# A change to a kernel

A Trainium2 kernel in Tile for eight cores. Each change is traced through the code before it is run; then its result is given, and at the end why.

## The inputs

From the reference program:

~~~python
kernel_name = 'mk_xattn_ffn_d1_seqx_r4_626ebd'
~~~

The reference program's inputs, by name, type and shape, before any split over the cores:

~~~text
x: bfloat16 [2, 512, 512]
ctx_512: bfloat16 [2, 1024, 128]
L0_xattn_Wq: bfloat16 [2048, 512]
L0_xattn_w_kc_q: bfloat16 [16, 128, 384]
L0_xattn_w_kc_kv: bfloat16 [16, 128, 128]
L0_xattn_W_qr: bfloat16 [16, 384, 64]
L0_xattn_W_kr: bfloat16 [16, 128, 64]
L0_xattn_Wo: bfloat16 [512, 2048]
L0_ffn_gate_w: bfloat16 [2048, 512]
L0_ffn_gate_b: bfloat16 [2048]
L0_ffn_val_w: bfloat16 [2048, 512]
L0_ffn_val_b: bfloat16 [2048]
L0_ffn_out_w: bfloat16 [512, 2048]
L0_ffn_out_b: bfloat16 [512]
~~~

## The kernel

This version passes the check below. Parts that the changes do not touch are left out, as marked.

~~~python
import ml_dtypes
import numpy as np
import concourse.bass as bass
import concourse.tile as tile
from concourse import mybir
from concourse.libnrt import PhysicalAddress, logical_to_physical_core_id
from concourse.kernels.custom_comms.operand import get_peer_info
BF = mybir.dt.bfloat16
F8 = mybir.dt.float8e4
F32 = mybir.dt.float32
OP = mybir.AluOpType
AF = mybir.ActivationFunctionType
AX = mybir.AxisListType
ET = mybir.EngineType
HS = ("core_b", "hbm")
ALL = ("core_a", "core_b", "hbm")
ZLO = 1e-20
ZHI = 1e30
GE = (ET.PE, ET.DVE, ET.Activation, ET.Pool, ET.SP)
MAGIC = 12582912.0
GROUP = [list(range(8))]
def input_shard_spec():
# ... lines 23 to 35 left out
def _q_tables():
    inv = (1.0 / 10000.0 ** (np.arange(0, 384, 2, dtype=np.float32) / np.float32(384))).astype(np.float32)
    f = np.arange(512, dtype=np.float32)[:, None] * inv[None, :]
    sin = np.repeat(np.sin(f), 2, axis=-1).T
    cos = np.repeat(np.cos(f), 2, axis=-1).T
    sp = np.concatenate([sin[192:], -sin[:192]], axis=0)
    t = np.stack([cos.reshape(3, 128, 512), sp.reshape(3, 128, 512)])
    return np.ascontiguousarray(t.transpose(2, 1, 0, 3)).astype(ml_dtypes.bfloat16)
def _kv_tables():
    inv = (1.0 / 10000.0 ** (np.arange(0, 128, 2, dtype=np.float32) / np.float32(128))).astype(np.float32)
    f = np.arange(1024, dtype=np.float32)[:, None] * inv[None, :]
    sin = np.repeat(np.sin(f), 2, axis=-1)
    cos = np.repeat(np.cos(f), 2, axis=-1)
    sg = np.concatenate([-sin[:, :64], sin[:, 64:]], axis=1)
    t = np.stack([cos, sg]).reshape(2, 128, 8, 128)
    return np.ascontiguousarray(t.transpose(1, 0, 2, 3)).astype(ml_dtypes.bfloat16)
def _route(arm, r):
    lg = arm.logical - arm.logical % 8 + r
    pa = PhysicalAddress.from_phys(logical_to_physical_core_id(lg, arm.node_id_4), node_id=arm.node_id_4)
    return get_peer_info(arm.pa, pa)
def _some_engines(mask, n, start):
    bits = [i for i in range(16) if mask >> i & 1]
    return sum(1 << bits[(start + k) % len(bits)] for k in range(n))
def kernel(tc: tile.TileContext, ins: dict, outs: list) -> None:
    nc = tc.nc
    V, A, T, G, SP = nc.vector, nc.scalar, nc.tensor, nc.gpsimd, nc.sync
# ... lines 62 to 65 left out
    with (
        tc.tile_pool(name="w", bufs=1) as W,
        tc.tile_pool(name="work", bufs=2) as K,
        tc.tile_pool(name="ptp", bufs=4) as PTP,
        tc.tile_pool(name="ps_s", bufs=3, space=bass.MemoryType.PSUM) as PS,
        tc.tile_pool(name="ps_a", bufs=1, space=bass.MemoryType.PSUM) as PA,
        tc.tile_pool(name="ps_c", bufs=3, space=bass.MemoryType.PSUM) as PC,
        tc.manual_schedule(engines={ET.PE, ET.DVE, ET.Activation, ET.SP, ET.Pool}),
    ):
        xt = W.tile([128, 4, 512], BF, name="xt", tag="e6")
        xr = ins["x"][0, :, :].rearrange("(t p) d -> p t d", p=128)
        ident = W.tile([128, 128], BF, name="ident")
        wq = W.tile([128, 4, 512], BF, name="wq", tag="e7")
        wqs = ins["L0_xattn_Wq"][:, :].rearrange("(h p) d -> p h d", p=128)
        wqr = W.tile([128, 4, 3, 64], BF, name="wqr")
        wkr = W.tile([128, 4, 64], BF, name="wkr")
        wkcq = W.tile([128, 4, 384], BF, name="wkcq")
        wkcqs = ins["L0_xattn_w_kc_q"][:, :, :].rearrange("h k q -> k h q")
        ctx = W.tile([128, 8, 128], BF, name="ctx")
        kvtab = W.tile([128, 2, 8, 128], BF, name="kvtab_s", tag="e8")
        qtab = W.tile([128, 3, 2, 512], BF, name="qtab_s", tag="e1")
        SP.dma_start(out=xt[:, 0, :], in_=xr[:, 0, :])
        A.dma_start(out=xt[:, 1, :], in_=xr[:, 1, :])
        SP.dma_start(out=wq[:, 0, :], in_=wqs[:, 0, :])
        A.dma_start(out=ident[:], in_=ident_d[:])
        SP.dma_start(out=xt[:, 2, :], in_=xr[:, 2, :])
        A.dma_start(out=xt[:, 3, :], in_=xr[:, 3, :])
# ... lines 93 to 101 left out
        wgv = W.tile([128, 2, 2, 512], BF, name="wgv", tag="e2")
        for i, n in enumerate(("L0_ffn_gate_w", "L0_ffn_val_w")):
            SP.dma_start(out=wgv[:, i, :, :], in_=ins[n][:, :].rearrange("(j p) d -> p j d", p=128))
        wout = W.tile([128, 4, 256], BF, name="wout")
        SP.dma_start(out=wout[:], in_=ins["L0_ffn_out_w"][:, :].rearrange("(o p) h -> p o h", p=128))
        wkv = W.tile([128, 4, 128], BF, name="wkv")
        SP.dma_start(out=wkv[:], in_=ins["L0_xattn_w_kc_kv"][:, :, :].rearrange("h k d -> k h d"))
        wo = W.tile([128, 4, 512], BF, name="wo")
# ... lines 110 to 112 left out
        xown = W.tile([128, 512], BF, name="xown")
        SP.dma_start(out=xown[:], in_=ins["x"][0, bass.ds(grp * 128, 128), :])
        gbr = W.tile([2, 2048], BF, name="gbr")
        vb = W.tile([128, 2048], BF, name="vb")
        ob = W.tile([128, 512], BF, name="ob")
# ... lines 118 to 120 left out
        negh = W.tile([128, 4], F32, name="negh")
        V.memset(negh[:], -0.5)
        onesf = W.tile([128, 128], F32, name="onesf")
        V.memset(onesf[:], 1.0)
        c128 = W.tile([128, 1], F32, name="c128")
        V.memset(c128[:], 128.0)
        wz = W.tile([128, 512], BF, name="wz")
        V.memset(wz[:], 0.0)
        kvr = W.tile([128, 8, 136], BF, name="kvr")
        G.memset(kvr[:, :, 128:129], 1.0)
        dum = W.tile([128, 1], F32, name="dum")
        A.activation(out=dum[:], in_=negh[:, 0:1], func=AF.Exp)
        def psc(dt=F32):
            return PC.tile([128, 512] if dt == F32 else [128, 1024], dt, tag="c", name="psc")
        def warm(n, m=512, pool=None):
            if pool is None:
                wp = PA.tile([128, 512], F32, tag="av", name="wp")
            else:
                wp = PS.tile([128, 512], F32, tag="sc", name="wp")
            for _ in range(n):
                T.matmul(wp[:, 0:m], lhsT=wz[:, 0:128], rhs=wz[:, 0:m], start=True, stop=True)
        def a4(ap, a=4):
            return ap.rearrange("p (a b) -> p a b", a=a)
        def ecopy(eng, dst, srct):
            if eng is A:
                A.copy(out=dst, in_=srct)
            else:
                V.tensor_copy(out=dst, in_=srct)
        wqc = W.tile([128, 4, 512], BF, name="wqc", tag="e5")
        wqm = W.tile([128, 4], F32, name="wqm")
        wqT = W.tile([128, 4, 512], BF, name="wqT")
        wqrT = W.tile([128, 2, 448], BF, name="wqrT")
        wkrT = W.tile([128, 2, 128], BF, name="wkrT")
        wfold = W.tile([128, 4, 6, 128], BF, name="wfold")
        woT = W.tile([128, 4, 512], BF, name="woT")
        vo = W.tile([128, 4, 512], BF, name="vo")
        starts = [0, 128, 256, 192, 320, 64]
        def wq_tr(h, eng=None):
            pt = psc(BF)
            for d in range(4):
                T.transpose(pt[:, d * 128 : (d + 1) * 128], wqc[:, h, d * 128 : (d + 1) * 128], ident[:])
            if eng is V:
                V.tensor_copy(out=wqT[:, :, h * 128 : (h + 1) * 128], in_=a4(pt[:, 0:512]))
            else:
                A.copy(out=wqT[:, :, h * 128 : (h + 1) * 128], in_=a4(pt[:, 0:512]))
        def rope_tr(p, eng):
            pt = psc(BF)
            for c in range(3):
                for j in range(2):
                    T.transpose(
                        pt[64 * j : 64 * j + 64, c * 128 : (c + 1) * 128], wqr[:, 2 * p + j, c, :], ident[:]
                    )
            T.transpose(
                pt[:, 384:512], wkr[:, 2 * p : 2 * p + 2, :].rearrange("p h r -> p (h r)"), ident[:]
            )
            ecopy(eng, wqrT[:, p, 0:384].rearrange("p (a c) -> p c a", c=3), a4(pt[:, 0:384], 3))
            ecopy(eng, wkrT[:, p, :], pt[:, 384:512])
            ecopy(eng, wqrT[:, p, 384:448], wqrT[:, p, 0:64])
        def fold(h, eng):
            lo = 64 * (h % 2)
            for part in range(2):
                pf = psc()
                for c in range(3):
                    s0 = starts[part * 3 + c]
                    T.matmul(
                        pf[:, c * 128 : (c + 1) * 128],
                        lhsT=wqrT[lo : lo + 64, h // 2, s0 : s0 + 128],
                        rhs=wkrT[lo : lo + 64, h // 2, :], start=True, stop=True,
                    )
                dst = wfold[:, h, part * 3 : part * 3 + 3, :]
                if eng is A:
                    A.copy(out=dst, in_=a4(pf[:, 0:384], 3))
                else:
                    V.tensor_copy(out=dst, in_=a4(pf[:, 0:384], 3))
        def vo_tr(h, eng):
            pt = psc(BF)
            for o in range(4):
                T.transpose(pt[:, o * 128 : (o + 1) * 128], wo[:, o, h * 128 : (h + 1) * 128], ident[:])
            ecopy(eng, woT[:, h, :], pt[:, 0:512])
        def vo_mm(h, eng):
            pf = psc()
            T.matmul(pf[:], lhsT=wkv[:, h, :], rhs=woT[:, h, :], start=True, stop=True)
            ecopy(eng, vo[:, h, :], pf[:])
        lnT = W.tile([128, 4, 512], BF, name="lnT", tag="f1")
        qpT = W.tile([128, 4, 512], BF, name="qpT")
        st_q = {}
        def qhk(h):
            pq = psc()
            for d in range(4):
                T.matmul(
                    pq[:], lhsT=wqT[:, d, h * 128 : (h + 1) * 128], rhs=lnT[:, d, :], start=d == 0, stop=d == 3
                )
            qT = K.tile([128, 512], BF, name="qT")
            A.copy(out=qT[:], in_=pq[:])
            st_q["qT"] = qT
            st_q["u"] = K.tile([128, 3, 2, 512], BF, name="u")
        def qbig(h, c):
            pb = psc()
            T.matmul(pb[:], lhsT=wkcq[:, h, c * 128 : (c + 1) * 128], rhs=st_q["qT"][:], start=True, stop=True)
            qb = K.tile([128, 512], BF, name="qb")
            A.copy(out=qb[:], in_=pb[:])
            for k in range(2):
                V.tensor_tensor(out=st_q["u"][:, c, k, :], in0=qb[:], in1=qtab[:, c, k, :], op=OP.mult)
        def qrot(h, cs):
            if 0 in cs:
                st_q["pq2"] = psc()
            pq2 = st_q["pq2"]
            for c in cs:
                for k in range(2):
                    T.matmul(
                        pq2[:], lhsT=wfold[:, h, k * 3 + c, :], rhs=st_q["u"][:, c, k, :],
                        start=k + c == 0, stop=k + c == 3,
                    )
            if 2 in cs:
                V.tensor_tensor(out=qpT[:, h, :], in0=pq2[:], in1=rbc[:], op=OP.mult)
        mv = W.tile([128, 4, 2], F32, name="mv")
        ve = W.tile([128, 4], F32, name="ve")
        rstd = W.tile([128, 4], F32, name="rstd")
        rbc = W.tile([128, 512], F32, name="rbc")
        identf = W.tile([128, 128], F32, name="identf")
        def ln_stats(t):
            st = K.tile([128, 6], F32, name="st")
            V.bn_stats(out=st[:], in_=xt[:, t, :])
            V.bn_aggr(out=mv[:, t, :], in_=st[:])
        def ln_rstd():
            V.tensor_scalar(out=ve[:], in0=mv[:, :, 1], scalar1=1e-5, scalar2=None, op0=OP.add)
            G.tensor_tensor(out=rstd[:], in0=ve[:], in1=negh[:], op=OP.pow)
        def ln_bcast():
            pr = psc()
            for t in range(4):
                T.matmul(
                    pr[:, t * 128 : (t + 1) * 128], lhsT=rstd[:, t : t + 1].broadcast_to([128, 128]), rhs=identf[:],
                    start=True, stop=True,
                )
            A.copy(out=rbc[:], in_=pr[:])
        def x_tr(t):
            pt = psc(BF)
            for d in range(4):
                T.transpose(pt[:, d * 128 : (d + 1) * 128], xt[:, t, d * 128 : (d + 1) * 128], ident[:])
            A.copy(out=lnT[:, :, t * 128 : (t + 1) * 128], in_=a4(pt[:, 0:512]))
        pq0 = PS.tile([128, 512], F32, tag="sc", name="pq0")
        def qhk0(t):
            for d in range(4):
                T.matmul(
                    pq0[:, t * 128 : (t + 1) * 128], lhsT=wqT[:, d, 0:128], rhs=lnT[:, d, t * 128 : (t + 1) * 128],
                    start=d == 0, stop=d == 3,
                )
        ln_stats(0)
        ln_stats(1)
        stw = K.tile([128, 6], F32, name="st")
        mvw = W.tile([128, 2], F32, name="mvw")
        V.bn_stats(out=stw[:], in_=wq[:, 0, :])
        V.bn_aggr(out=mvw[:], in_=stw[:])
        V.tensor_scalar(out=wqc[:, 0, :], in0=wq[:, 0, :], scalar1=mvw[:, 0:1], scalar2=None, op0=OP.subtract)
        V.tensor_copy(out=identf[:], in_=ident[:])
# ... lines 276 to 278 left out
        kt = W.tile([128, 8, 128], BF, name="kt")
        kc = W.tile([128, 8, 128], BF, name="kc")
        G.tensor_tensor(out=kt[:, :, 0:64], in0=ctx[:, :, 64:128], in1=kvtab[:, 1, :, 0:64], op=OP.mult)
        fall = [W.tile([128, 8, 256], BF, name="fall%d" % f) for f in range(2)]
# ... lines 283 to 293 left out
        st_q["qT"] = K.tile([128, 512], BF, name="qT")
        st_q["u"] = K.tile([128, 3, 2, 512], BF, name="u")
        A.copy(out=st_q["qT"][:], in_=pq0[:])
        rope_tr(0, A)
        warm(1)
        V.tensor_tensor(out=kt[:, :, 64:128], in0=ctx[:, :, 0:64], in1=kvtab[:, 1, :, 64:128], op=OP.mult)
        V.tensor_tensor(out=kc[:], in0=ctx[:], in1=kvtab[:, 0, :, :], op=OP.mult)
        qbig(0, 0)
        V.tensor_tensor(out=kvr[:, :, 0:128], in0=kc[:], in1=kt[:], op=OP.add)
        kvrT = W.tile([128, 1024], BF, name="kvrT")
        qbig(0, 1)
        fold(0, A)
        qbig(0, 2)
        ln_bcast()
        pk = psc(BF)
        for b in range(8):
            T.transpose(pk[:, b * 128 : (b + 1) * 128], kvr[:, b, 0:128], ident[:])
        A.copy(out=kvrT[:, 0:512], in_=pk[:, 0:512])
        qrot(0, (0, 1, 2))
        A.copy(out=kvrT[:, 512:1024], in_=pk[:, 512:1024])
        rope_tr(1, A)
        def wq_center(h):
            junk = K.tile([128, 1024], BF, name="junk", tag="ka")
            A.activation(out=junk[:, 0:512], in_=wq[:, h, :], func=AF.Identity, accum_out=wqm[:, h : h + 1])
            eng = V if h == 1 else G
            eng.tensor_scalar(
                out=wqm[:, h : h + 1], in0=wqm[:, h : h + 1], scalar1=1.0 / 512, scalar2=None, op0=OP.mult
            )
            eng.tensor_scalar(
                out=wqc[:, h, :], in0=wq[:, h, :], scalar1=wqm[:, h : h + 1], scalar2=None, op0=OP.subtract
            )
        wq_center(1)
        G.memset(fall[1][:], 0.0)
        wsrc = (wgv[:, 0, :, :], wgv[:, 1, :, :], wout[:, :, :])
        asum = W.tile([128, 3], F32, name="asum")
        hp = W.tile([128, 3], F32, name="hp")
        hn = W.tile([128, 3], F32, name="hn")
        gsc = W.tile([128, 3], F32, name="gsc")
        wgvT = W.tile([128, 2, 4, 256], BF, name="wgvT")
        woutT = W.tile([128, 2, 512], BF, name="woutT")
        wgvA = [W.tile([128, 8, 4, 256], BF, name="wgvA%d" % i) for i in range(2)]
        woutA = W.tile([128, 8, 2, 512], BF, name="woutA")
        def gam_sum(i, eng):
            if eng is A:
                junk = K.tile([128, 1024], BF, name="junk", tag="ka")
                A.activation(
                    out=junk[:], in_=wsrc[i].rearrange("p a b -> p (a b)"), func=AF.Abs,
                    accum_out=asum[:, i : i + 1],
                )
                return
            V.tensor_reduce(
                out=asum[:, i : i + 1], in_=wsrc[i].rearrange("p a b -> p (a b)"), axis=AX.X, op=OP.add,
                apply_absolute_value=True,
            )
        gall = W.tile([16, 8, 3], F32, name="gall")
        def gam_send():
            pg = psc()
            T.matmul(pg[0:16, 0:3], lhsT=onesf[:, 0:16], rhs=asum[:], start=True, stop=True)
            gs = W.tile([16, 3], F32, name="gs")
            V.tensor_copy(out=gs[:], in_=pg[0:16, 0:3])
            with tc.collective(replica_groups=GROUP, shared_outs=[gall[:]], sems=1) as cc:
                inc = cc.remote_dma_broadcast_einops(
                    gall[:], gs[:], remote_sem=cc.sems[0], repeat="R p f -> S p R f"
                )
                cc.wait_inc(cc.sems[0], inc, acquire=[gall[:]])
        def gam_get():
# ... lines 360 to 363 left out
            gam = W.tile([128, 3], F32, name="gam")
# ... lines 365 to 372 left out
        def tern_q(i):
            sf = wsrc[i].rearrange("p a b -> p (a b)")
            lo = K.tile([128, 1024], BF, name="tlo", tag="ka")
            hi = K.tile([128, 1024], BF, name="thi", tag="kc")
            qw = K.tile([128, 1024], BF, name="qw", tag="kb")
            V.tensor_scalar(out=lo[:], in0=sf, scalar1=hn[:, i : i + 1], scalar2=None, op0=OP.is_lt)
            V.tensor_scalar(out=hi[:], in0=sf, scalar1=hp[:, i : i + 1], scalar2=None, op0=OP.is_gt)
            V.tensor_tensor(out=qw[:], in0=hi[:], in1=lo[:], op=OP.subtract)
            st_w[i] = qw
        def tern_t(i):
            qw = st_w[i]
            pt = psc(BF)
            if i < 2:
                for d in range(4):
                    for j in range(2):
                        T.transpose(
                            pt[:, d * 256 + j * 128 : d * 256 + (j + 1) * 128],
                            qw[:, j * 512 + d * 128 : j * 512 + (d + 1) * 128], ident[:],
                        )
                V.tensor_copy(out=wgvT[:, i, :, :].rearrange("p a b -> p (a b)"), in_=pt[:])
            else:
                for j in range(2):
                    for o in range(4):
                        T.transpose(
                            pt[:, j * 512 + o * 128 : j * 512 + (o + 1) * 128],
                            qw[:, o * 256 + j * 128 : o * 256 + (j + 1) * 128], ident[:],
                        )
                V.tensor_copy(out=woutT[:].rearrange("p a b -> p (a b)"), in_=pt[:])
        def gather(dst, srct):
            with tc.collective(replica_groups=GROUP, shared_outs=[dst], sems=1) as cc:
                inc = cc.remote_dma_broadcast_einops(dst, srct, remote_sem=cc.sems[0], repeat="R p f -> S p R f")
                cc.wait_inc(cc.sems[0], inc, acquire=[dst])
        def gather_w(i):
            gather(
                wgvA[i][:].rearrange("p r b c -> p r (b c)"), wgvT[:, i, :, :].rearrange("p b c -> p (b c)")
            )
        def gather_o():
            gather(woutA[:].rearrange("p r a b -> p r (a b)"), woutT[:].rearrange("p a b -> p (a b)"))
        ctxA = W.tile([128, 4, 3, 128], BF, name="ctxA")
        ctxB = W.tile([128, 512], BF, name="ctxB")
        zA = W.tile([128, 3, 4], F32, name="zA")
        st_a = {}
        def S(h, lb):
            sc = PS.tile([128, 512], F32, tag="sc", name="sc")
            T.matmul(sc[:], lhsT=kvrT[:, lb * 128 : (lb + 1) * 128], rhs=qpT[:, h, :], start=True, stop=True)
            pe = PTP.tile([128, 512], BF, name="pe")
            A.activation(out=pe[:], in_=sc[:], func=AF.Exp)
            st_a[lb] = pe
        def AV(h, lb):
            if lb == 0:
                st_a["av"] = PA.tile([128, 4, 256], F32, tag="av", name="av")
            av = st_a["av"]
            for sb in range(4):
                T.matmul(
                    av[:, sb, 0:129], lhsT=st_a[lb][:, sb * 128 : (sb + 1) * 128], rhs=kvr[:, lb, 0:129],
                    start=lb == 0 and sb % 2 == 0, stop=lb == 7 and sb % 2 == 1,
                )
        def norm(h):
            av = st_a["av"]
            rz = K.tile([128, 4], F32, name="rz")
            V.reciprocal(out=rz[:], in_=av[:, :, 128])
            if h == 3:
                guard(av[:, :, 128], 4, "b")
            cn = K.tile([128, 4, 128], BF, name="cn")
            for f in range(2) if h == 3 else [slice(0, 4)]:
                fs = slice(2 * f, 2 * f + 2) if h == 3 else f
                n = 2 if h == 3 else 4
                V.tensor_tensor(
                    out=cn[:, fs, :], in0=av[:, fs, 0:128],
                    in1=rz[:, fs].unsqueeze(2).broadcast_to([128, n, 128]), op=OP.mult,
                )
            if h < 3:
                V.tensor_copy(out=zA[:, h, :], in_=av[:, :, 128])
            st_a["cn"] = cn
        def cn_tr(h):
            pt = psc(BF)
            for sb in range(4):
                T.transpose(pt[:, sb * 128 : (sb + 1) * 128], st_a["cn"][:, sb, :], ident[:])
            V.tensor_copy(out=ctxA[:, :, h, :], in_=a4(pt[:, 0:512]))
        def run(fs):
            for f in fs:
                f[0](*f[1:])
        rcA = W.tile([128, 4, 3, 128], BF, name="rcA")
        rcB = W.tile([128, 4, 128], BF, name="rcB")
        voA = []
        st_c = {}
        w1v = wgvA[1][:].rearrange("p r b c -> p r (b c)")
        wov = woutA[:].rearrange("p r a b -> p r (a b)")
        def open_group():
            voA.extend(W.tile([128, 4, 512], BF, name="voA%d" % g, tag=t) for g, t in enumerate(("e6", "e7", "e5", "e8")))
            st_c["cm"] = tc.collective(
                replica_groups=GROUP, shared_outs=[rcA[:], rcB[:], w1v, wov] + [v[:] for v in voA], sems=5, stream="p"
            )
            st_c["cc"] = st_c["cm"].__enter__()
        def group_send(i, srcf, dstf):
            cc = st_c["cc"]
            for arm in tc.SwitchCoreId([ET.Pool], n=128):
                r = arm.logical % 8
                base = r - r % 4
                trs = []
                for j in range(4):
                    pi = _route(arm, base + j)
                    trs.append(
                        bass.RemoteDMATransfer(
                            dma_engine_mask=_some_engines(pi.peer_dma_mask, 4, 4 * j),
                            srcs=[srcf(j)],
                            dsts=[bass.Dst(dstf(r % 4), rid=pi.peer_routing_id, pnc=pi.peer_pid,
                                           write_sem=cc.sems[i].sem)],
                        )
                    )
                cc.remote_dma_fused(trs)
        def wcast(i, dst, srct):
            cc = st_c["cc"]
            cc.remote_dma_broadcast_einops(dst, srct, remote_sem=cc.sems[3 + i], repeat="R p f -> S p R f")
        def vo_send():
            open_group()
            group_send(
                0, lambda j: vo[:].rearrange("p a b -> p (a b)"), lambda g: voA[g][:].rearrange("p a b -> p (a b)")
            )
        zst = {}
        def guard(z, n, tag):
            c1 = W.tile([128, n], F32, name="zc1" + tag)
            c2 = W.tile([128, n], F32, name="zc2" + tag)
            zcn = W.tile([128, 1], F32, name="zcn" + tag)
            V.tensor_scalar(out=c1[:], in0=z, scalar1=ZLO, scalar2=None, op0=OP.is_ge)
            V.scalar_tensor_tensor(
                out=c2[:], in0=z, scalar=ZHI, in1=c1[:], op0=OP.is_le, op1=OP.mult, accum_out=zcn[:]
            )
            zst[tag] = zcn
        def flag(tag, eng):
            pz = PC.tile([128, 512], F32, tag="c", name="pz")
            T.matmul(pz[0:1, 0:1], lhsT=zst[tag][:], rhs=onesf[:, 0:1], start=True, stop=True)
            zi = W.tile([1, 1], mybir.dt.int32, name="zi" + tag)
            ecopy(eng, zi[:], pz[0:1, 0:1])
            zst[tag] = zi
        def fallback(off, qs, dst, pp):
            def fps(dt=F32):
                return pp[0].tile([128, 512] if dt == F32 else [128, 1024], dt, tag=pp[1], name="fps")
            m2 = K.tile([128, 2], F32, name="m2")
            nm = K.tile([128, 1], F32, name="nm")
            for f in range(2):
                sc = fps()
                T.matmul(sc[:], lhsT=qs, rhs=kvrT[:, 512 * f : 512 * f + 512], start=True, stop=True)
                V.tensor_reduce(out=m2[:, f : f + 1], in_=sc[:], axis=AX.X, op=OP.max)
            V.tensor_reduce(out=nm[:], in_=m2[:], axis=AX.X, op=OP.max)
            V.tensor_scalar(out=nm[:], in0=nm[:], scalar1=-1.0, scalar2=None, op0=OP.mult)
            pf = K.tile([128, 1024], BF, name="pf", tag="ka")
            for f in range(2):
                sc = fps()
                T.matmul(sc[:], lhsT=qs, rhs=kvrT[:, 512 * f : 512 * f + 512], start=True, stop=True)
                A.activation(out=pf[:, 512 * f : 512 * f + 512], in_=sc[:], func=AF.Exp, bias=nm[:])
            pT = fps(BF)
            for lb in range(8):
                T.transpose(pT[:, lb * 128 : (lb + 1) * 128], pf[:, lb * 128 : (lb + 1) * 128], ident[:])
            pfT = K.tile([128, 1024], BF, name="pfT", tag="kb")
            V.tensor_copy(out=pfT[:], in_=pT[:])
            avf = fps()
            for lb in range(8):
                T.matmul(
                    avf[:, 0:129], lhsT=pfT[:, lb * 128 : (lb + 1) * 128], rhs=kvr[:, lb, 0:129],
                    start=lb == 0, stop=lb == 7,
                )
            rzf = K.tile([128, 1], F32, name="rzf")
            V.reciprocal(out=rzf[:], in_=avf[:, 128:129])
            cnf = K.tile([128, 128], BF, name="cnf")
            V.tensor_scalar(out=cnf[:], in0=avf[:, 0:128], scalar1=rzf[:], scalar2=None, op0=OP.mult)
            pc = fps(BF)
            T.transpose(pc[:, 0:128], cnf[:], ident[:])
            V.tensor_copy(out=dst, in_=pc[:, 0:128])
        def redo(tag, full, hs):
            good = nc.values_load(zst[tag][0:1, 0:1], engines=GE, min_val=0, max_val=full)
            with tc.If(good < full):
                with tc.For_i(0, 4, 1) as it:
                    off = it * 128
                    for h in hs:
                        if h == 3:
                            dst = ctxB[:, bass.ds(off, 128)]
                        else:
                            dst = ctxA[:].rearrange("p a b c -> p (a b c)")[:, bass.ds(it * 384 + h * 128, 128)]
                        fallback(off, qpT[:, h, bass.ds(off, 128)], dst, (PS, "sc") if tag == "b" else (PC, "c"))
        def guard_a():
            guard(zA[:].rearrange("p a b -> p (a b)"), 12, "a")
        def send_a():
            redo("a", 1536, (0, 1, 2))
            group_send(
                1, lambda j: ctxA[:, j, :, :].rearrange("p a b -> p (a b)"),
                lambda g: rcA[:, g, :, :].rearrange("p a b -> p (a b)"),
            )
        fills = {
            0: {2: [(wq_tr, 1, V), (wq_center, 2), (gam_sum, 0, V), (gam_sum, 1, V)],
                4: [(fold, 1, V), (gam_sum, 2, A)], 9: [(wq_tr, 2), (gam_send,), (vo_tr, 0, V), (vo_mm, 0, V)]},
            1: {2: [(fold, 2, V), (wq_center, 3)], 4: [(gam_get,), (tern_q, 0)], 6: [(vo_tr, 1, A)], 8: [(tern_t, 0), (gather_w, 0)],
                9: [(wq_tr, 3), (vo_mm, 1, A), (vo_tr, 2, V)]},
            2: {2: [(fold, 3, V), (vo_mm, 2, A), (vo_tr, 3, V)], 3: [(vo_mm, 3, V), (vo_send,)]},
            3: {2: [(guard_a,)], 3: [(flag, "a", V)], 5: [(send_a,), (tern_q, 1)], 6: [(tern_q, 2)],
                9: [(tern_t, 1)]},
        }
        for h in range(4):
            def fill(k):
                run(fills[h].get(k, []))
# ... lines 573 to 610 left out
            AV(h, 7)
            norm(h)
        xs = psc()
        T.matmul(xs[:], lhsT=ident[:], rhs=xown[:], start=True, stop=False)
        flag("b", A)
        def xs_mm(g, h):
            T.matmul(
                xs[:], lhsT=rcA[:, g, h, :] if h < 3 else rcB[:, g, :], rhs=voA[g][:, h, :], start=False,
                stop=g == 3 and h == 3,
            )
        cc = st_c["cc"]
        cc.wait_inc(cc.sems[0], 16, acquire=[v[:] for v in voA])
        cc.wait_inc(cc.sems[1], 16, acquire=[rcA[:]])
        for f in range(2):
            if f == 0:
                for h in range(3):
                    xs_mm(0, h)
            else:
                xs_mm(1, 0)
            pt = PS.tile([128, 1024], BF, tag="sc", name="pt3")
            for k in range(2):
                T.transpose(pt[:, k * 128 : (k + 1) * 128], st_a["cn"][:, 2 * f + k, :], ident[:])
            ecopy((A, V)[f], ctxB[:, 256 * f : 256 * f + 256], pt[:, 0:256])
        redo("b", 512, (3,))
        group_send(2, lambda j: ctxB[:, j * 128 : (j + 1) * 128], lambda g: rcB[:, g, :])
        wcast(0, wgvA[1][:].rearrange("p r b c -> p r (b c)"), wgvT[:, 1, :, :].rearrange("p b c -> p (b c)"))
        for g in range(1, 4):
            for h in range(3):
                if g > 1 or h > 0:
                    xs_mm(g, h)
        tern_t(2)
        wcast(1, woutA[:].rearrange("p r a b -> p r (a b)"), woutT[:].rearrange("p a b -> p (a b)"))
        cc.wait_inc(cc.sems[2], 16, acquire=[rcB[:]])
        for g in range(4):
            xs_mm(g, 3)
        A.activation(out=dum[:], in_=negh[:, 0:1], func=AF.Silu)
        st2 = W.tile([128, 6], F32, name="st2")
        mv2 = W.tile([128, 2], F32, name="mv2")
        V.bn_stats(out=st2[:], in_=xs[:])
        V.bn_aggr(out=mv2[:], in_=st2[:])
        ve2 = W.tile([128, 1], F32, name="ve2")
        rs2 = W.tile([128, 1], F32, name="rs2")
        rl2 = W.tile([128, 1], F32, name="rl2")
        r127 = W.tile([128, 1], F32, name="r127")
        V.tensor_scalar(out=ve2[:], in0=mv2[:, 1:2], scalar1=1e-5, scalar2=None, op0=OP.add)
        G.tensor_tensor(out=rs2[:], in0=ve2[:], in1=negh[:, 0:1], op=OP.pow)
        G.tensor_scalar(out=rl2[:], in0=rs2[:], scalar1=127.0 * 1e5, scalar2=None, op0=OP.mult)
        xc = W.tile([128, 512], F32, name="xc", tag="e5")
        V.tensor_scalar(out=xc[:], in0=xs[:], scalar1=mv2[:, 0:1], scalar2=None, op0=OP.subtract)
        mx = W.tile([128, 1], F32, name="mx")
        V.tensor_reduce(out=mx[:], in_=xc[:], axis=AX.X, op=OP.max, apply_absolute_value=True)
        imx = W.tile([128, 1], F32, name="imx")
        V.reciprocal(out=imx[:], in_=mx[:])
        sx = W.tile([128, 1], F32, name="sx")
        V.tensor_scalar(out=sx[:], in0=imx[:], scalar1=127.0, scalar2=rl2[:], op0=OP.mult, op1=OP.min)
        warm(17)
        xq = W.tile([128, 512], BF, name="xq")
        xq1 = W.tile([128, 512], F32, name="xq1", tag="e4")
        xqT = W.tile([128, 4, 128], BF, name="xqT")
        xb = W.tile([128, 512], F32, name="xb", tag="e8")
        sls = [slice(0, 256), slice(256, 512)]
        for sl in sls:
            V.tensor_scalar(out=xq1[:, sl], in0=xc[:, sl], scalar1=sx[:], scalar2=127.0, op0=OP.mult, op1=OP.min)
        for sl in sls:
            V.tensor_scalar(out=xq1[:, sl], in0=xq1[:, sl], scalar1=-128.0, scalar2=MAGIC, op0=OP.max, op1=OP.add)
        for sl in sls:
            V.tensor_scalar(out=xq[:, sl], in0=xq1[:, sl], scalar1=MAGIC, scalar2=None, op0=OP.subtract)
        gx = W.tile([128, 1], F32, name="gx")
        V.tensor_scalar(out=gx[:], in0=mx[:], scalar1=rs2[:], scalar2=1e-5, op0=OP.mult, op1=OP.max)
        sgv = W.tile([128, 2], F32, name="sgv")
        V.tensor_scalar(out=sgv[:], in0=gsc[:, 0:2], scalar1=gx[:], scalar2=None, op0=OP.mult)
        for f in range(2):
            pt = psc(BF)
            for d in range(2):
                T.transpose(
                    pt[:, d * 128 : (d + 1) * 128], xq[:, f * 256 + d * 128 : f * 256 + (d + 1) * 128], ident[:]
                )
            A.copy(out=xqT[:, 2 * f : 2 * f + 2, :].rearrange("p a b -> p (a b)"), in_=pt[:, 0:256])
        warm(2)
        isg = W.tile([128, 1], F32, name="isg")
        V.reciprocal(out=isg[:], in_=sgv[:, 0:1])
        hl = W.tile([128, 2], BF, name="hl")
        V.tensor_copy(out=hl[:, 0:1], in_=isg[:])
        V.tensor_tensor(out=hl[:, 1:2], in0=isg[:], in1=hl[:, 0:1], op=OP.subtract)
        hlT = W.tile([2, 128], BF, name="hlT")
        hh = W.tile([128, 4, 512], F32, name="hh", tag="e1")
        hm = W.tile([128, 5], F32, name="hm")
        hf = hh[:].rearrange("p a b -> p (a b)")
        x3 = W.tile([128, 512], F32, name="x3", tag="e4")
        A.copy(out=x3[:], in_=xs[:])
        G.tensor_tensor(out=xb[:], in0=x3[:], in1=ob[:], op=OP.add)
        cc.wait_inc(cc.sems[3], 16, acquire=[w1v])
        cc.wait_inc(cc.sems[4], 16, acquire=[wov])
        st_c["cm"].__exit__(None, None, None)
        chunks = ((0, 512), (512, 512), (1024, 512), (1536, 256), (1792, 256))
        def hmax(c):
            c0, w = chunks[c]
            V.tensor_reduce(
                out=hm[:, c : c + 1], in_=hf[:, c0 : c0 + w], axis=AX.X, op=OP.max, apply_absolute_value=True
            )
        for c, (c0, w) in enumerate(chunks):
            cs = slice(c0, c0 + w)
            ga = PS.tile([128, 512], F32, tag="sc", name="ga")
            va = psc()
            def wsl(i, d):
                if w == 512:
                    return wgvA[i][:, 2 * c : 2 * c + 2, d, :]
                return wgvA[i][:, c0 // 256, d, :]
            def val_mm():
                for d in range(4):
                    T.matmul(va[:, 0:w], lhsT=xqT[:, d, :], rhs=wsl(1, d), start=d == 0, stop=d == 3)
            if c < 3:
                val_mm()
            if c == 0:
                ph = psc(BF)
                T.transpose(ph[0:2, 0:128], hl[:], ident[:])
                V.tensor_copy(out=hlT[:], in_=ph[0:2, 0:128])
            for d in range(4):
# ... lines 729 to 732 left out
            g2 = K.tile([128, 512], F32, name="g2", tag="kb")
            v1 = K.tile([128, 512], F32, name="v1", tag="kc")
# ... lines 735 to 742 left out
        mh = W.tile([128, 1], F32, name="mh")
        V.tensor_reduce(out=mh[:], in_=hm[:], axis=AX.X, op=OP.max)
        imh = W.tile([128, 1], F32, name="imh")
        V.reciprocal(out=imh[:], in_=mh[:])
        sh = W.tile([128, 1], F32, name="sh")
        V.tensor_scalar(out=sh[:], in0=imh[:], scalar1=127.0, scalar2=127.0 * 1e5, op0=OP.mult, op1=OP.min)
        warm(13)
        hqT = W.tile([128, 16, 128], BF, name="hqT", tag="f1")
        po = [PA.tile([128, 512], F32, tag="av", name="po2a"), PS.tile([128, 512], F32, tag="sc", name="po2b")]
        q1 = [K.tile([128, 512], F32, name="q1", tag=("ka", "kb", "kb", "kc")[c]) for c in range(4)]
        hq = [K.tile([128, 512], BF, name="hq", tag=("qT", "qT", "qb", "qb")[c]) for c in range(4)]
        pts = {}
        def q_r(c):
            A.activation(out=q1[c][:], in_=hh[:, c, :], func=AF.Relu, scale=sh[:], bias=c128[:])
        def q_v(c):
            if c == 0:
                for sl in sls:
                    V.tensor_scalar(
                        out=q1[0][:, sl], in0=hh[:, 0, sl], scalar1=sh[:], scalar2=127.0, op0=OP.mult, op1=OP.min
                    )
                for sl in sls:
                    V.tensor_scalar(
                        out=q1[0][:, sl], in0=q1[0][:, sl], scalar1=-128.0, scalar2=MAGIC, op0=OP.max, op1=OP.add
                    )
                for sl in sls:
                    V.tensor_scalar(out=hq[0][:, sl], in0=q1[0][:, sl], scalar1=MAGIC, scalar2=None, op0=OP.subtract)
            else:
                V.tensor_scalar(out=q1[c][:], in0=q1[c][:], scalar1=255.0, scalar2=MAGIC, op0=OP.min, op1=OP.add)
                V.tensor_scalar(
                    out=hq[c][:], in0=q1[c][:], scalar1=MAGIC + 128.0, scalar2=None, op0=OP.subtract
                )
        def q_t(c):
            pts[c] = psc(BF)
            for j in range(4):
                T.transpose(pts[c][:, j * 128 : (j + 1) * 128], hq[c][:, j * 128 : (j + 1) * 128], ident[:])
        def q_e(c, eng):
            dst = hqT[:, 4 * c : 4 * c + 4, :].rearrange("p a b -> p (a b)")
            if eng is A:
                A.copy(out=dst, in_=pts[c][:, 0:512])
            else:
                V.tensor_copy(out=dst, in_=pts[c][:, 0:512])
        def q_m(c):
            for f in range(2):
                for j in range(4):
                    k = 4 * c + j
                    T.matmul(
                        po[f][:, 0:256], lhsT=hqT[:, k, :], rhs=woutA[:, k // 2, k % 2, 256 * f : 256 * f + 256],
                        start=k == 0, stop=k == 15,
                    )
        def q_mm(ks):
            for k in ks:
                for f in range(2):
                    T.matmul(
                        po[f][:, 0:256], lhsT=hqT[:, k, :], rhs=woutA[:, k // 2, k % 2, 256 * f : 256 * f + 256],
                        start=k == 0, stop=k == 15,
                    )
        q_r(1)
        q_r(2)
        q_v(0)
        for f in range(2):
            pts[0] = psc(BF)
            for j in range(2):
                T.transpose(pts[0][:, j * 128 : (j + 1) * 128], hq[0][:, 256 * f + j * 128 : 256 * f + (j + 1) * 128],
                            ident[:])
            ecopy(A, hqT[:, 2 * f : 2 * f + 2, :].rearrange("p a b -> p (a b)"), pts[0][:, 0:256])
        q_r(3)
        q_v(1)
        q_v(2)
        warm(1, pool=PS)
        q_mm((0, 1))
        q_t(1)
        q_e(1, V)
        q_mm((2, 3))
        q_t(2)
        q_e(2, A)
        q_v(3)
        q_mm((4, 5, 6, 7))
        q_t(3)
        q_e(3, V)
        q_mm((8, 9, 10, 11))
        q_m(3)
        so = W.tile([128, 1], F32, name="so")
        V.tensor_scalar(out=so[:], in0=mh[:], scalar1=1e-5, scalar2=gsc[:, 2:3], op0=OP.max, op1=OP.mult)
        fin = W.tile([128, 2, 256], BF, name="fin")
        oview = out[:, :, :].rearrange("b (g p) d -> p (b g) d", p=128)
        for f in range(2):
            V.scalar_tensor_tensor(
                out=fin[:, f, :], in0=po[f][:, 0:256], scalar=so[:], in1=xb[:, 256 * f : 256 * f + 256],
                op0=OP.mult, op1=OP.add,
            )
        with tc.collective(
# ... lines 834 to 847 left out
        for f in range(2):
            (SP if f == 0 else A).dma_start(out=oview[:, :, 256 * f : 256 * f + 256], in_=fall[f][:])
~~~

## The check

Each version is built for the chip and then run in the instruction-level simulator with its race detector on. The run must end, and the outputs must be finite and agree with the reference within bounds. A version can fail by a data race, a semaphore race, a deadlock, NaN or inf, wrong values, a read of memory that it has not written, or a refusal by the build. The simulator fills memory that was never written with NaN and refuses most reads of bytes that still belong to an earlier tile. Tile gives a tile its slot at its first write; tiles of one tag take their slots in the order in which the code first writes them, while other ready work may be reordered; a deadlock over slots is found when the kernel is built. The race detector takes semaphore waits and drains, with what follows from them, as order. Queue order serves between TensorE's matmuls and transposes, except in the row-tile case below; on another engine it does not order a compute instruction's write after an earlier compute instruction's read, whatever the distance. It also counts as data races, when nothing orders them, two engines on one PSUM bank and 32-partition quadrant, reads included; two matmuls from different row tiles of one tiling mode into one bank and quadrant; and two Pool instructions in which different Q7 cores both read or both write the same 16 partitions, the cores being counted from each operand's start partition. A wait on an engine's compute instruction covers its earlier compute instructions. Most reads of SBUF or PSUM bytes last written under another tensor's name are refused, padding included.

## Change 1, to the kernel above

~~~diff
--- before.py
+++ after.py
@@ -153,7 +153,9 @@
         wkrT = W.tile([128, 2, 128], BF, name="wkrT")
         wfold = W.tile([128, 4, 6, 128], BF, name="wfold")
         woT = W.tile([128, 4, 512], BF, name="woT")
-        vo = W.tile([128, 4, 512], BF, name="vo")
+        vo = W.tile([128, 2052], BF, name="vo")
+        wom = W.tile([128, 4], F32, name="wom")
+        wob = W.tile([128, 4], BF, name="wob")
         starts = [0, 128, 256, 192, 320, 64]
         def wq_tr(h, eng=None):
             pt = psc(BF)
@@ -192,15 +194,41 @@
                     A.copy(out=dst, in_=a4(pf[:, 0:384], 3))
                 else:
                     V.tensor_copy(out=dst, in_=a4(pf[:, 0:384], 3))
-        def vo_tr(h, eng):
+        def vo_tr(h):
             pt = psc(BF)
             for o in range(4):
                 T.transpose(pt[:, o * 128 : (o + 1) * 128], wo[:, o, h * 128 : (h + 1) * 128], ident[:])
-            ecopy(eng, woT[:, h, :], pt[:, 0:512])
+            hs = slice(h, h + 1)
+            A.activation(out=woT[:, h, :], in_=pt[:, 0:512], func=AF.Identity, accum_out=wom[:, hs])
+            G.tensor_scalar(out=wob[:, hs], in0=wom[:, hs], scalar1=1.0 / 512, scalar2=None, op0=OP.mult)
+            G.tensor_scalar(out=wom[:, hs], in0=wom[:, hs], scalar1=-1.0 / 512, scalar2=None, op0=OP.mult)
+            G.tensor_scalar(
+                out=woT[:, h, :], in0=woT[:, h, :], scalar1=1.0, scalar2=wom[:, hs], op0=OP.mult, op1=OP.add
+            )
         def vo_mm(h, eng):
             pf = psc()
             T.matmul(pf[:], lhsT=wkv[:, h, :], rhs=woT[:, h, :], start=True, stop=True)
-            ecopy(eng, vo[:, h, :], pf[:])
+            ecopy(eng, vo[:, h * 512 : (h + 1) * 512], pf[:])
+        def vo_mean():
+            pf = psc()
+            for h in range(4):
+                T.matmul(pf[:, h : h + 1], lhsT=wkv[:, h, :], rhs=wob[:, h : h + 1], start=True, stop=True)
+            V.tensor_copy(out=vo[:, 2048:2052], in_=pf[:, 0:4])
+        mvx = W.tile([128, 2], F32, name="mvx")
+        ones2 = W.tile([2, 512], BF, name="ones2")
+        nmT = W.tile([2, 128], BF, name="nmT")
+        def x_mean():
+            st = K.tile([128, 6], F32, name="st")
+            V.bn_stats(out=st[:], in_=xown[:])
+            V.bn_aggr(out=mvx[:], in_=st[:])
+            nm2 = W.tile([128, 2], BF, name="nm2")
+            V.tensor_scalar(out=nm2[:, 0:1], in0=mvx[:, 0:1], scalar1=-1.0, scalar2=None, op0=OP.mult)
+            V.scalar_tensor_tensor(
+                out=nm2[:, 1:2], in0=mvx[:, 0:1], scalar=-1.0, in1=nm2[:, 0:1], op0=OP.mult, op1=OP.subtract
+            )
+            pn = psc(BF)
+            T.transpose(pn[0:2, 0:128], nm2[:], ident[:])
+            V.tensor_copy(out=nmT[:], in_=pn[0:2, 0:128])
         lnT = W.tile([128, 4, 512], BF, name="lnT", tag="f1")
         qpT = W.tile([128, 4, 512], BF, name="qpT")
         st_q = {}
@@ -324,6 +352,7 @@
             )
         wq_center(1)
         G.memset(fall[1][:], 0.0)
+        G.memset(ones2[:], 1.0)
         wsrc = (wgv[:, 0, :, :], wgv[:, 1, :, :], wout[:, :, :])
         asum = W.tile([128, 3], F32, name="asum")
         hp = W.tile([128, 3], F32, name="hp")
@@ -459,7 +488,7 @@
         w1v = wgvA[1][:].rearrange("p r b c -> p r (b c)")
         wov = woutA[:].rearrange("p r a b -> p r (a b)")
         def open_group():
-            voA.extend(W.tile([128, 4, 512], BF, name="voA%d" % g, tag=t) for g, t in enumerate(("e6", "e7", "e5", "e8")))
+            voA.extend(W.tile([128, 2052], BF, name="voA%d" % g, tag=t) for g, t in enumerate(("e6", "e7", "e5", "e8")))
             st_c["cm"] = tc.collective(
                 replica_groups=GROUP, shared_outs=[rcA[:], rcB[:], w1v, wov] + [v[:] for v in voA], sems=5, stream="p"
             )
@@ -487,7 +516,7 @@
         def vo_send():
             open_group()
             group_send(
-                0, lambda j: vo[:].rearrange("p a b -> p (a b)"), lambda g: voA[g][:].rearrange("p a b -> p (a b)")
+                0, lambda j: vo[:], lambda g: voA[g][:]
             )
         zst = {}
         def guard(z, n, tag):
@@ -516,7 +545,7 @@
                 V.tensor_reduce(out=m2[:, f : f + 1], in_=sc[:], axis=AX.X, op=OP.max)
             V.tensor_reduce(out=nm[:], in_=m2[:], axis=AX.X, op=OP.max)
             V.tensor_scalar(out=nm[:], in0=nm[:], scalar1=-1.0, scalar2=None, op0=OP.mult)
-            pf = K.tile([128, 1024], BF, name="pf", tag="ka")
+            pf = K.tile([128, 1024], BF, name="pf", tag="u")
             for f in range(2):
                 sc = fps()
                 T.matmul(sc[:], lhsT=qs, rhs=kvrT[:, 512 * f : 512 * f + 512], start=True, stop=True)
@@ -524,7 +553,7 @@
             pT = fps(BF)
             for lb in range(8):
                 T.transpose(pT[:, lb * 128 : (lb + 1) * 128], pf[:, lb * 128 : (lb + 1) * 128], ident[:])
-            pfT = K.tile([128, 1024], BF, name="pfT", tag="kb")
+            pfT = K.tile([128, 1024], BF, name="pfT", tag="u")
             V.tensor_copy(out=pfT[:], in_=pT[:])
             avf = fps()
             for lb in range(8):
@@ -560,12 +589,11 @@
             )
         fills = {
             0: {2: [(wq_tr, 1, V), (wq_center, 2), (gam_sum, 0, V), (gam_sum, 1, V)],
-                4: [(fold, 1, V), (gam_sum, 2, A)], 9: [(wq_tr, 2), (gam_send,), (vo_tr, 0, V), (vo_mm, 0, V)]},
-            1: {2: [(fold, 2, V), (wq_center, 3)], 4: [(gam_get,), (tern_q, 0)], 6: [(vo_tr, 1, A)], 8: [(tern_t, 0), (gather_w, 0)],
-                9: [(wq_tr, 3), (vo_mm, 1, A), (vo_tr, 2, V)]},
-            2: {2: [(fold, 3, V), (vo_mm, 2, A), (vo_tr, 3, V)], 3: [(vo_mm, 3, V), (vo_send,)]},
-            3: {2: [(guard_a,)], 3: [(flag, "a", V)], 5: [(send_a,), (tern_q, 1)], 6: [(tern_q, 2)],
-                9: [(tern_t, 1)]},
+                4: [(fold, 1, V), (gam_sum, 2, A)], 9: [(wq_tr, 2), (gam_send,), (vo_tr, 0)]},
+            1: {2: [(fold, 2, V), (wq_center, 3)], 4: [(gam_get,), (tern_q, 0)], 5: [(vo_mm, 0, V)], 6: [(vo_tr, 1)],
+                8: [(tern_t, 0), (gather_w, 0), (vo_tr, 2)], 9: [(wq_tr, 3), (vo_mm, 1, A), (vo_tr, 3)]},
+            2: {2: [(fold, 3, V), (vo_mm, 2, A)], 3: [(vo_mm, 3, V), (vo_mean,), (vo_send,)], 5: [(x_mean,)]},
+            3: {2: [(guard_a,)], 3: [(flag, "a", V)], 5: [(send_a,), (tern_q, 1)], 6: [(tern_q, 2)]},
         }
         for h in range(4):
             def fill(k):
@@ -612,31 +640,34 @@
             norm(h)
         xs = psc()
         T.matmul(xs[:], lhsT=ident[:], rhs=xown[:], start=True, stop=False)
+        T.matmul(xs[:], lhsT=nmT[:], rhs=ones2[:], start=False, stop=False)
         flag("b", A)
         def xs_mm(g, h):
             T.matmul(
-                xs[:], lhsT=rcA[:, g, h, :] if h < 3 else rcB[:, g, :], rhs=voA[g][:, h, :], start=False,
-                stop=g == 3 and h == 3,
+                xs[:], lhsT=rcA[:, g, h, :] if h < 3 else rcB[:, g, :], rhs=voA[g][:, h * 512 : (h + 1) * 512],
+                start=False, stop=g == 3 and h == 3,
+            )
+        def xm_mm(g, h):
+            T.matmul(
+                pmn[:, 0:1], lhsT=rcA[:, g, h, :] if h < 3 else rcB[:, g, :],
+                rhs=voA[g][:, 2048 + h : 2049 + h], start=g + h == 0, stop=g == 3 and h == 3,
             )
         cc = st_c["cc"]
         cc.wait_inc(cc.sems[0], 16, acquire=[v[:] for v in voA])
         cc.wait_inc(cc.sems[1], 16, acquire=[rcA[:]])
         for f in range(2):
-            if f == 0:
-                for h in range(3):
-                    xs_mm(0, h)
-            else:
-                xs_mm(1, 0)
+            xs_mm(0, f)
             pt = PS.tile([128, 1024], BF, tag="sc", name="pt3")
             for k in range(2):
                 T.transpose(pt[:, k * 128 : (k + 1) * 128], st_a["cn"][:, 2 * f + k, :], ident[:])
             ecopy((A, V)[f], ctxB[:, 256 * f : 256 * f + 256], pt[:, 0:256])
         redo("b", 512, (3,))
         group_send(2, lambda j: ctxB[:, j * 128 : (j + 1) * 128], lambda g: rcB[:, g, :])
+        tern_t(1)
         wcast(0, wgvA[1][:].rearrange("p r b c -> p r (b c)"), wgvT[:, 1, :, :].rearrange("p b c -> p (b c)"))
-        for g in range(1, 4):
+        for g in range(4):
             for h in range(3):
-                if g > 1 or h > 0:
+                if g > 0 or h > 1:
                     xs_mm(g, h)
         tern_t(2)
         wcast(1, woutA[:].rearrange("p r a b -> p r (a b)"), woutT[:].rearrange("p a b -> p (a b)"))
@@ -644,37 +675,46 @@
         for g in range(4):
             xs_mm(g, 3)
         A.activation(out=dum[:], in_=negh[:, 0:1], func=AF.Silu)
-        st2 = W.tile([128, 6], F32, name="st2")
-        mv2 = W.tile([128, 2], F32, name="mv2")
-        V.bn_stats(out=st2[:], in_=xs[:])
-        V.bn_aggr(out=mv2[:], in_=st2[:])
+        v2 = W.tile([128, 1], F32, name="v2")
         ve2 = W.tile([128, 1], F32, name="ve2")
         rs2 = W.tile([128, 1], F32, name="rs2")
-        rl2 = W.tile([128, 1], F32, name="rl2")
-        r127 = W.tile([128, 1], F32, name="r127")
-        V.tensor_scalar(out=ve2[:], in0=mv2[:, 1:2], scalar1=1e-5, scalar2=None, op0=OP.add)
-        G.tensor_tensor(out=rs2[:], in0=ve2[:], in1=negh[:, 0:1], op=OP.pow)
-        G.tensor_scalar(out=rl2[:], in0=rs2[:], scalar1=127.0 * 1e5, scalar2=None, op0=OP.mult)
-        xc = W.tile([128, 512], F32, name="xc", tag="e5")
-        V.tensor_scalar(out=xc[:], in0=xs[:], scalar1=mv2[:, 0:1], scalar2=None, op0=OP.subtract)
+        sqj = K.tile([128, 512], BF, name="sqj", tag="qb")
+        A.activation(out=sqj[:], in_=xs[:], func=AF.Square, scale=512.0**-0.5, accum_out=v2[:])
         mx = W.tile([128, 1], F32, name="mx")
-        V.tensor_reduce(out=mx[:], in_=xc[:], axis=AX.X, op=OP.max, apply_absolute_value=True)
+        V.tensor_reduce(out=mx[:], in_=xs[:], axis=AX.X, op=OP.max, apply_absolute_value=True)
         imx = W.tile([128, 1], F32, name="imx")
         V.reciprocal(out=imx[:], in_=mx[:])
         sx = W.tile([128, 1], F32, name="sx")
-        V.tensor_scalar(out=sx[:], in0=imx[:], scalar1=127.0, scalar2=rl2[:], op0=OP.mult, op1=OP.min)
-        warm(17)
+        V.tensor_scalar(
+            out=sx[:], in0=imx[:], scalar1=127.0, scalar2=127.0 * 1e5 * 1e-5**-0.5, op0=OP.mult, op1=OP.min
+        )
+        warm(3)
+        pmn = PS.tile([128, 512], F32, tag="sc", name="pmn")
+        for g in range(4):
+            for h in range(4):
+                xm_mm(g, h)
+        warm(5)
         xq = W.tile([128, 512], BF, name="xq")
         xq1 = W.tile([128, 512], F32, name="xq1", tag="e4")
         xqT = W.tile([128, 4, 128], BF, name="xqT")
         xb = W.tile([128, 512], F32, name="xb", tag="e8")
         sls = [slice(0, 256), slice(256, 512)]
-        for sl in sls:
-            V.tensor_scalar(out=xq1[:, sl], in0=xc[:, sl], scalar1=sx[:], scalar2=127.0, op0=OP.mult, op1=OP.min)
-        for sl in sls:
-            V.tensor_scalar(out=xq1[:, sl], in0=xq1[:, sl], scalar1=-128.0, scalar2=MAGIC, op0=OP.max, op1=OP.add)
-        for sl in sls:
-            V.tensor_scalar(out=xq[:, sl], in0=xq1[:, sl], scalar1=MAGIC, scalar2=None, op0=OP.subtract)
+        A.activation(out=xq1[:, sls[1]], in_=xs[:, sls[1]], func=AF.Relu, scale=sx[:], bias=c128[:])
+        V.tensor_scalar(
+            out=xq1[:, sls[0]], in0=xs[:, sls[0]], scalar1=sx[:], scalar2=127.0, op0=OP.mult, op1=OP.min
+        )
+        V.tensor_scalar(
+            out=xq1[:, sls[0]], in0=xq1[:, sls[0]], scalar1=-128.0, scalar2=MAGIC, op0=OP.max, op1=OP.add
+        )
+        V.tensor_scalar(out=xq[:, sls[0]], in0=xq1[:, sls[0]], scalar1=MAGIC, scalar2=None, op0=OP.subtract)
+        V.tensor_scalar(
+            out=xq1[:, sls[1]], in0=xq1[:, sls[1]], scalar1=255.0, scalar2=MAGIC, op0=OP.min, op1=OP.add
+        )
+        V.tensor_scalar(
+            out=xq[:, sls[1]], in0=xq1[:, sls[1]], scalar1=MAGIC + 128.0, scalar2=None, op0=OP.subtract
+        )
+        V.tensor_scalar(out=ve2[:], in0=v2[:], scalar1=1e-5, scalar2=None, op0=OP.add)
+        G.tensor_tensor(out=rs2[:], in0=ve2[:], in1=negh[:, 0:1], op=OP.pow)
         gx = W.tile([128, 1], F32, name="gx")
         V.tensor_scalar(out=gx[:], in0=mx[:], scalar1=rs2[:], scalar2=1e-5, op0=OP.mult, op1=OP.max)
         sgv = W.tile([128, 2], F32, name="sgv")
@@ -697,7 +737,9 @@
         hm = W.tile([128, 5], F32, name="hm")
         hf = hh[:].rearrange("p a b -> p (a b)")
         x3 = W.tile([128, 512], F32, name="x3", tag="e4")
-        A.copy(out=x3[:], in_=xs[:])
+        mt = W.tile([128, 1], F32, name="mt")
+        V.tensor_tensor(out=mt[:], in0=pmn[:, 0:1], in1=mvx[:, 0:1], op=OP.add)
+        A.activation(out=x3[:], in_=xs[:], func=AF.Identity, bias=mt[:])
         G.tensor_tensor(out=xb[:], in0=x3[:], in1=ob[:], op=OP.add)
         cc.wait_inc(cc.sems[3], 16, acquire=[w1v])
         cc.wait_inc(cc.sems[4], 16, acquire=[wov])
@@ -781,21 +823,12 @@
                 A.copy(out=dst, in_=pts[c][:, 0:512])
             else:
                 V.tensor_copy(out=dst, in_=pts[c][:, 0:512])
-        def q_m(c):
-            for f in range(2):
-                for j in range(4):
-                    k = 4 * c + j
-                    T.matmul(
-                        po[f][:, 0:256], lhsT=hqT[:, k, :], rhs=woutA[:, k // 2, k % 2, 256 * f : 256 * f + 256],
-                        start=k == 0, stop=k == 15,
-                    )
-        def q_mm(ks):
+        def q_mm(ks, f):
             for k in ks:
-                for f in range(2):
-                    T.matmul(
-                        po[f][:, 0:256], lhsT=hqT[:, k, :], rhs=woutA[:, k // 2, k % 2, 256 * f : 256 * f + 256],
-                        start=k == 0, stop=k == 15,
-                    )
+                T.matmul(
+                    po[f][:, 0:256], lhsT=hqT[:, k, :], rhs=woutA[:, k // 2, k % 2, 256 * f : 256 * f + 256],
+                    start=k == 0, stop=k == 15,
+                )
         q_r(1)
         q_r(2)
         q_v(0)
@@ -809,18 +842,21 @@
         q_v(1)
         q_v(2)
         warm(1, pool=PS)
-        q_mm((0, 1))
+        q_mm((0, 1, 2, 3), 0)
         q_t(1)
         q_e(1, V)
-        q_mm((2, 3))
+        q_mm((0, 1, 2, 3), 1)
         q_t(2)
         q_e(2, A)
         q_v(3)
-        q_mm((4, 5, 6, 7))
+        q_mm((4, 5, 6, 7), 0)
+        q_mm((4, 5), 1)
         q_t(3)
         q_e(3, V)
-        q_mm((8, 9, 10, 11))
-        q_m(3)
+        q_mm((8, 9, 10, 11), 0)
+        q_mm((6, 7), 1)
+        q_mm((12, 13, 14, 15), 0)
+        q_mm((8, 9, 10, 11, 12, 13, 14, 15), 1)
         so = W.tile([128, 1], F32, name="so")
         V.tensor_scalar(out=so[:], in0=mh[:], scalar1=1e-5, scalar2=gsc[:, 2:3], op0=OP.max, op1=OP.mult)
         fin = W.tile([128, 2, 256], BF, name="fin")
~~~

### Trace

1. The diff, hunk by hunk.
   - vo becomes [128, 2052] BF. New wom [128,4] F32 and wob [128,4] BF.
   - vo_tr loses its engine argument: A copies with an accumulator, then three G ops run on wom, wob and woT. vo_mm indexes vo flat. New vo_mean (vo columns 2048:2052), and x_mean (mvx, nm2, nmT, one bank of tag "c").
   - ones2 [2,512] is memset on G.
   - voA[g] becomes [128, 2052] under tags e6, e7, e5, e8; vo_send passes flat views.
   - In fallback, pf and pfT move from "ka"/"kb" to "u".
   - fills: the vo work is reordered, and tern_t(1) leaves head 3.
   - xs gains a K=2 matmul, xs_mm is reordered, xm_mm is new, and tern_t(1) now follows group_send(2).
   - The second norm works directly on xs (Square accumulator, sqj under "qb"); pmn is under "sc"; half of xq goes through Relu; xc, mv2 and rl2 go.
   - x3 gains the bias mt.
   - q_mm is split by f, and q_m goes.

2. Algebra. woT[:, h, :] has 512 output columns per partition. wom is first their sum, then wob = sum/512 and wom = -sum/512, then woT = woT*1.0 + wom. So each row of woT has about zero mean over d, and vo = wkv.T @ woT inherits that. xs = xown + nmT.T @ ones2 + attention, where nm2 column 0 is bf16(-m) and column 1 is `in0 * -1.0 - in1`, the remainder. Two rows of ones add both, so the mean of x is removed to beyond bf16. Rounding in woT and vo leaves only a tiny row mean. Square with scale 512**-0.5 sums to the variance. The removed mean returns in `bias=mt[:]`: pmn holds the attention mean through vo columns 2048..2051, and mvx the mean of x. The formula agrees.

3. Does the looser clamp on sx change values? The old bound was rs2*127e5 and the new one is 127e5*1e-5**-0.5, which is never smaller. They differ only when mx*rs2 < 1e-5, that is, when a row's normalised maximum is almost zero. The maximum of a centred row is at least its standard deviation, so ordinary drawn rows never come near that.

4. Quantising half 1: Relu(xs*sx + 128), min 255, + MAGIC, then minus MAGIC+128. Clamping v+128 to [0,255] and subtracting 128 gives [-128,127]. MAGIC+128 = 12583040 is exact in fp32. q_r and q_v(1) use this form already. Half 0 keeps the old chain; x3 reuses tag e4 only after xq has read xq1.

5. vo_tr on the machine. A reads pt (PSUM) and writes woT bf16 and wom[:, hs] fp32. G reads SBUF only, so the rule that GpSimd cannot touch PSUM holds. G then writes wob from wom, rewrites wom in place, and rewrites woT in place with wom as scalar. All start at partition 0 and cover 128 partitions, so each Q7 core touches its own 16. The dependences all go through tiles, and the framework tracks RAW, WAR and WAW between instructions. vo_mm(h) comes later in each list: tr 0 at (0,9), mm 0 at (1,5); tr 1 at (1,6), mm 1 at (1,9); tr 2 at (1,8), mm 2 at (2,2); tr 3 at (1,9), mm 3 at (2,3). vo_mean follows all four, so wob is fully written.

6. Are all 2052 columns of vo written before the send? The vo_mm calls cover 0..2047 and vo_mean 2048..2051, and vo_send follows in the same list. vo_mean's four matmuls use start=True on distinct columns of one bank; each clears bits but not data, and nothing accumulates there. Semaphore counts: four transfers per sender, four engines each, and four senders per receiver give 16, as `cc.wait_inc(cc.sems[0], 16` expects.

7. Could the G ops behind gam_send and gather_w(0) on Pool close a cycle over cores? Each core makes those sends before its own following vo_tr ops, and no send waits for a later vo result of a peer. No cycle forms.

8. PC slots (3). x_mean takes one and frees it after nmT. At the tail xs holds one and the others (pz, tern_t, xq transposes) turn over in two. A held pq2 in the left-out loop still leaves two. Heads need no bank count change: sc 3 + av 2 + c 3 = 8.

9. PS slots: the two pt3 tiles are read before pmn is written; pmn is read by `V.tensor_tensor(out=mt[:]` before the first ga in program order. Even if ga chunks wrap onto that slot, the reader is already ahead of them.

10. Work-pool slots. tern_q(1) and tern_q(2) now hold both "kb" slots until tern_t(1) and tern_t(2), with redo("b") between. A "kb" tile in the fallback would wait for a slot held past the branch. pfT is now under "u", whose last normal tile fed qpT[:, 3, :], needed before head 3's scores. pf and pfT fill its two slots. In redo("a") six allocations turn over the two, each finished before reuse. "kb" gets no other user before tern_t(2). sqj under "qb" follows the last qbig, and hq comes later.

11. The xs bank: A Square and V tensor_reduce both read it, as do A Relu and V tensor_scalar. The Trainium skill says that even two reads from different engines on one bank and quadrant collide. Both are accesses to one PSUM tensor, and the framework serialises any same-bank pair of two engines within a tensor. That orders them.

12. The K=2 matmul into xs starts at partition 0, as does the K=128 one. Could they be different row tiles? A two-row operand and a full one are not two row tiles of one tiling mode, and both sit at row 0. start=False follows `start=True` on ident/xown, so it accumulates. nmT is written in head 2, ones2 by G early.

13. xs_mm order: (0,0), (0,1), then the loop with `g > 0 or h > 1` gives (0,2), (1,0)..(3,2), then h=3 for all g: 16, each once, stop at (3,3). xm_mm starts at (0,0) and stops at (3,3), after the sems[2] wait. voA[3] is last read there, before xb takes e8.

14. q_mm: f=0 takes 0-3, 4-7, 8-11, 12-15; f=1 takes 0-3, 4-5, 6-7, 8-15. Each k runs once, start at 0, stop at 15. k 4-7 come after q_e(1), 8-11 after q_e(2), 12-15 after q_e(3).

15. Space. Growth: ones2 1024, nmT 256, vo and four voA up to 32 each (160), and about six small tiles at 32 each, less four removed: about 1.5 KiB per partition. Printed large tiles: W about 171,600, work pool about 31,400, ptp 4,096, so near 207,000 of about 212,992. This is close, but left-out lines may hold tiles, so no total can be formed. The printed lines show no overflow.

16. Forecast: no printed line yields a fault. The riskiest new accesses are the paired A and V reads of the xs bank, closed by same-tensor bank serialisation, and the fallback tiles, closed by `tag="u"`. The remaining doubt is SBUF space, with any unseen tiles. The version should pass.

Verdict before the run: it passes the check (chance of passing: 85 in 100).

### Result

The version passed the check.

## Why change 1 passed

A near version deadlocked:

~~~text
concourse.bass_interp.DeadlockException: Deadlock detected!
Tile pfT_1462 (needed by I-1423, BassTileConditionalBlock from kernel.py::573) is waiting for a slot of tag 'kb' of pool 'work' (bufs=2); all of that tag's slots are held by qw_1341, qw_1355.
If the tiles on a line above must be live at the same time, raise bufs= for their tag or give some of them another tag.
Core 0, ins I-1480, BassTileSwitchBlock from kernel.py::498 deadlocked waiting for instruction I-1479, InstTensorCopy from kernel.py::570 to complete in instruction I-1480
[cut]
~~~

From that version to this one:

~~~diff
--- before.py
+++ after.py
@@ -546,5 +546,5 @@
             V.tensor_reduce(out=nm[:], in_=m2[:], axis=AX.X, op=OP.max)
             V.tensor_scalar(out=nm[:], in0=nm[:], scalar1=-1.0, scalar2=None, op0=OP.mult)
-            pf = K.tile([128, 1024], BF, name="pf", tag="ka")
+            pf = K.tile([128, 1024], BF, name="pf", tag="u")
             for f in range(2):
                 sc = fps()
@@ -554,5 +554,5 @@
             for lb in range(8):
                 T.transpose(pT[:, lb * 128 : (lb + 1) * 128], pf[:, lb * 128 : (lb + 1) * 128], ident[:])
-            pfT = K.tile([128, 1024], BF, name="pfT", tag="kb")
+            pfT = K.tile([128, 1024], BF, name="pfT", tag="u")
             V.tensor_copy(out=pfT[:], in_=pT[:])
             avf = fps()
@@ -640,5 +640,4 @@
             norm(h)
         xs = psc()
-        pmn = PS.tile([128, 512], F32, tag="sc", name="pmn")
         T.matmul(xs[:], lhsT=ident[:], rhs=xown[:], start=True, stop=False)
         T.matmul(xs[:], lhsT=nmT[:], rhs=ones2[:], start=False, stop=False)
@@ -691,4 +690,5 @@
         )
         warm(3)
+        pmn = PS.tile([128, 512], F32, tag="sc", name="pmn")
         for g in range(4):
             for h in range(4):
~~~

The easiest place to break is the branch in `redo("b", 512, (3,))`. The change moves `tern_t(1)` from head 3's list to after `group_send(2, ...)`. Both qw tiles, written by `tern_q(1)` and `tern_q(2)` under tag "kb" of the `bufs=2` pool, are therefore still unread when the branch comes. Nothing in the branch can free them.

The near version still had `pfT = K.tile([128, 1024], BF, name="pfT", tag="kb")`. Its message says exactly this: pfT_1462 waits for a "kb" slot, all held by qw_1341 and qw_1355. Their readers `tern_t(1)` and `tern_t(2)` stand after the block. The line that begins `Core 0`, a Switch block waiting for an InstTensorCopy, is likely `group_send(2)` waiting for the stuck fallback.

Here pf and pfT use `tag="u"`, whose two slots have no later ordinary user in the printed lines. The original kernel kept pfT under "kb" safely because `tern_t(1)` ran in head 3's list, leaving one slot free.

The rule is that the slot of a tile that is still to be read, as both qw tiles are here, is freed only after its last reader; this fits the holders that the message names. The move of pmn's `tile()` call does not bear on it, since a slot is taken at the first write. The deadlock was found while building, so it gave no program.

On a chip. No chip run of this version is shown, and a pass in the simulator leaves that open.

The trace in hindsight. Step 10 decided it: both qw tiles held across `redo("b")`, with pfT moved to "u". The near version's message confirms that mechanism. Step 15's sum is slightly low; Recounted: 16 `xs_mm` matmuls (18 into xs with the two before them), 16 `xm_mm` matmuls, six fallback allocations under "u" for three heads, 8 PSUM banks and about 1.5 KiB growth. With that growth the printed tiles of 256 bytes or more come to about 208,700 bytes per partition, and to about 210,600 with the small ones, still under about 212,800.

Step 10's claims on the last u and qb tiles, step 8's pq2 remark and step 15's total rest partly on left-out lines. The pass settles space, the A and V reads of the xs bank and the order of the K=2 matmul, for the build and the simulator only.

To carry over. When a tile's last reader is moved past a conditional block under `tc.manual_schedule`, count that tag's held slots against `bufs` and check every tile allocated inside the block, since with the written order kept a block cannot wait for a slot whose reader comes after it.
